# Batched multi-head cross-attention with output projection, residual and layer norm

A Trainium2 kernel in raw Bass, and a series of changes to it. Each change is traced through the code, then its result is given.

The kernel folds the query and key weights into `A` and the value and output weights into `M`. For each of 8 batches it walks 13 tiles of up to 128 (head, query) rows against 1444 keys in three chunks. TensorE writes scores, next-batch query projections and context transposes into five `ring` PSUM banks, transposes the exponentials into two `tbank` banks and sums the context product in `pv`. ScalarE takes the exponentials and the rounded high halves, VectorE the maxima, low halves, scaling and normalisation, GpSimd splits the context, and the sync and scalar queues move data. Counting semaphores order everything: `bank_of` fixes each bank's order of use, and `bank_free` makes TensorE await the last reader of the bank's previous content.

## The reference

~~~python
import numpy as np
import jax
import jax.numpy as jnp
def _softmax(x, axis=-1):
    return jax.nn.softmax(x, axis=axis)
def _gelu(x):
    return jax.nn.gelu(x, approximate=True)
def _silu(x):
    return jax.nn.silu(x)
def _sigmoid(x):
    return jax.nn.sigmoid(x)
def _layernorm(x, axis=-1, eps=1e-05):
    m = jnp.mean(x, axis=axis, keepdims=True)
    v = jnp.var(x, axis=axis, keepdims=True)
    return (x - m) / jnp.sqrt(v + eps)
def _scatter_add(tgt, idx, src, axis=0):
    return tgt.at[idx].add(src)
def _segment_sum(src, seg, n):
    return jax.ops.segment_sum(src, seg, n)
kernel_name = 'mk_xattn_seq_d1_seqx_r8_172d52'
def setup_inputs(seed: int=0):
    np.random.seed(seed)
    _w = jnp.asarray
    def _rec_inputs():
        import jax
        import jax.numpy as jnp
        _rk = jax.random.key(seed)
        x = 7.22e-05 + 1 * jax.random.normal(jax.random.fold_in(_rk, 1), (8, 100, 128), jnp.float32)
        _lenS = 100 - jax.random.randint(jax.random.fold_in(_rk, 7), (8,), 0, max(1, 100 // 4) + 1, jnp.int32)
        _lenS2 = 1444 - jax.random.randint(jax.random.fold_in(_rk, 8), (8,), 0, max(1, 1444 // 4) + 1, jnp.int32)
        _ctx_1024P = jax.random.normal(jax.random.fold_in(_rk, 11), (8, 16, 128), jnp.float32)
        _ctx_1024c = jax.random.dirichlet(jax.random.fold_in(_rk, 511), 0.3 * jnp.ones((16,), jnp.float32), (8, 1444))
        _ctx_1024t = jnp.einsum('bsk,bkd->bsd', _ctx_1024c, _ctx_1024P)
        _ctx_1024t = _ctx_1024t * jax.lax.rsqrt(jnp.mean(jnp.square(_ctx_1024t)) + 1e-12) * 0.953939
        ctx_1024 = 4.13588e-05 + 0.999923 * (_ctx_1024t + 0.3 * jax.random.normal(jax.random.fold_in(_rk, 611), (8, 1444, 128), jnp.float32))
        return (x, ctx_1024)
    x, ctx_1024 = _rec_inputs()
    def _L0_xattn_setup():
        import jax, jax.numpy as jnp
        import numpy as np
        N_HEAD, M_DIM, K_DIM, V_DIM = (16, 128, 64, 64)
        LN_EPS = 1e-05
        key = jax.random.key(seed)
        ks = jax.random.split(key, 10)
        B, L = (4, 256)
        q = jax.random.normal(ks[0], (B, L, M_DIM), dtype=jnp.float32)
        k = jax.random.normal(ks[1], (B, L, M_DIM), dtype=jnp.float32)
        v = jax.random.normal(ks[2], (B, L, M_DIM), dtype=jnp.float32)
        s = 1.0 / np.sqrt(M_DIM)
        W_qs = jax.random.normal(ks[3], (M_DIM, N_HEAD * K_DIM), dtype=jnp.float32) * s
        W_ks = jax.random.normal(ks[4], (M_DIM, N_HEAD * K_DIM), dtype=jnp.float32) * s
        W_vs = jax.random.normal(ks[5], (M_DIM, N_HEAD * V_DIM), dtype=jnp.float32) * s
        fc_w = jax.random.normal(ks[6], (N_HEAD * V_DIM, M_DIM), dtype=jnp.float32) * (1.0 / np.sqrt(N_HEAD * V_DIM))
        fc_b = jnp.zeros((M_DIM,), dtype=jnp.float32)
        ln_g = jnp.ones((M_DIM,), dtype=jnp.float32)
        ln_b = jnp.zeros((M_DIM,), dtype=jnp.float32)
        return {'q': q, 'k': k, 'v': v, 'W_qs': W_qs, 'W_ks': W_ks, 'W_vs': W_vs, 'fc_w': fc_w, 'fc_b': fc_b, 'ln_g': ln_g, 'ln_b': ln_b}
    _L0_xattn_all = _L0_xattn_setup()
    _L0_xattn_in = {k: v for k, v in _L0_xattn_all.items() if k in ('W_qs', 'W_ks', 'W_vs', 'fc_w', 'fc_b', 'ln_g', 'ln_b')}
    del _L0_xattn_all
    return {'x': x, 'ctx_1024': ctx_1024, 'L0_xattn_W_qs': _L0_xattn_in['W_qs'], 'L0_xattn_W_ks': _L0_xattn_in['W_ks'], 'L0_xattn_W_vs': _L0_xattn_in['W_vs'], 'L0_xattn_fc_w': _L0_xattn_in['fc_w'], 'L0_xattn_fc_b': _L0_xattn_in['fc_b'], 'L0_xattn_ln_g': _L0_xattn_in['ln_g'], 'L0_xattn_ln_b': _L0_xattn_in['ln_b']}
def reference(x, ctx_1024, L0_xattn_W_qs, L0_xattn_W_ks, L0_xattn_W_vs, L0_xattn_fc_w, L0_xattn_fc_b, L0_xattn_ln_g, L0_xattn_ln_b):
    import jax
    import jax.numpy as jnp
    def _L0_xattn_ref(q, k, v, W_qs, W_ks, W_vs, fc_w, fc_b, ln_g, ln_b):
        import jax, jax.numpy as jnp
        import numpy as np
        N_HEAD, M_DIM, K_DIM, V_DIM = (16, 128, 64, 64)
        LN_EPS = 1e-05
        B, Lq, _ = q.shape
        residual = q
        qh = (q @ W_qs).reshape(B, Lq, N_HEAD, K_DIM)
        kh = (k @ W_ks).reshape(B, k.shape[1], N_HEAD, K_DIM)
        vh = (v @ W_vs).reshape(B, v.shape[1], N_HEAD, V_DIM)
        temperature = np.power(K_DIM, 0.5).astype(np.float32)
        attn = jnp.einsum('bqhd,bkhd->bhqk', qh, kh) / temperature
        attn = jax.nn.softmax(attn, axis=-1)
        out = jnp.einsum('bhqk,bkhd->bqhd', attn, vh).reshape(B, Lq, N_HEAD * V_DIM)
        out = out @ fc_w + fc_b
        x = out + residual
        mu = jnp.mean(x, axis=-1, keepdims=True)
        var = jnp.mean(jnp.square(x - mu), axis=-1, keepdims=True)
        return (x - mu) * jax.lax.rsqrt(var + LN_EPS) * ln_g + ln_b
    x = _L0_xattn_ref(x, ctx_1024, ctx_1024, L0_xattn_W_qs, L0_xattn_W_ks, L0_xattn_W_vs, L0_xattn_fc_w, L0_xattn_fc_b, L0_xattn_ln_g, L0_xattn_ln_b)
    return x
_drawn_inputs = setup_inputs
def setup_inputs(seed=0):
    import zlib
    import numpy as np
    out = dict(_drawn_inputs(seed))
    spreads = {'L0_xattn_fc_b': (0.0, 0.1), 'L0_xattn_ln_g': (1.0, 0.2), 'L0_xattn_ln_b': (0.0, 0.1)}
    factors = {}
    for name, (base, spread) in spreads.items():
        noise = np.random.default_rng([zlib.crc32(name.encode()), seed]).standard_normal(out[name].shape)
        drawn = base * np.exp(spread * noise) if base else spread * noise
        out[name] = jnp.asarray(drawn.astype(out[name].dtype))
    for name, factor in factors.items():
        out[name] = (out[name] * factor).astype(out[name].dtype)
    return out
~~~

## The kernel

This version passes the check below.

~~~python
from contextlib import ExitStack
import concourse.bass as bass
from concourse import mybir
F32 = mybir.dt.float32
F32R = mybir.dt.float32r
ALU = mybir.AluOpType
ACT = mybir.ActivationFunctionType
AX = mybir.AxisListType
P = 128
HEADS = 16
WARM_UP = 8
KD = 64
TEMPERATURE = float(KD) ** 0.5
LN_EPS = 1e-5
SLOTS = 12
CHUNKS = 3
CS = SLOTS // CHUNKS
QG = 4
RING = 5
TBANKS = 2
GROUPS = [range(0, 3), range(3, 6), range(6, 9), range(9, 13)]
NG = len(GROUPS)
SIDE = {3: [("q", 0)], 4: [("proj", 0)], 5: [("ctxT", 0)], 6: [("q", 1)], 8: [("ctxT", 1)], 9: [("q", 2)],
        11: [("ctxT", 2)], 12: [("q", 3)]}
NEXT = ("q", "ctxT")
PREV = ("proj",)
def cross_attention(nc, x, ctx, w_q, w_k, w_v, fc_w, fc_b, ln_g, ln_b, out):
    B, Q, D = x.shape
    K = ctx.shape[1]
    V = fc_w.shape[1]
    ROWS = HEADS * Q
    TILES = -(-ROWS // P)
    PAIRS = HEADS * KD // P
    FULL, REST = divmod(K, SLOTS)
    assert D == P and V == P and Q <= P and REST == CS and TILES == GROUPS[-1].stop
    def keys_on(c):
        return FULL + 1 if c == 0 else FULL
    WIDTH = [CS * keys_on(c) for c in range(CHUNKS)]
    START = [sum(WIDTH[:c]) for c in range(CHUNKS)]
    assert sum(WIDTH) == K and max(WIDTH) <= 512
    def rows(t):
        return min(P, ROWS - P * t)
    def group_of(t):
        return next(g for g in range(NG) if t in GROUPS[g])
    def group_rows(g):
        return sum(rows(t) for t in GROUPS[g])
    NC = CHUNKS * TILES
    QBLOCKS = HEADS // QG
    QB = QG * Q
    def q_block_of(t):
        return (P * t + rows(t) - 1) // QB
    def step_entries(t):
        scores = [("s", t + 1, c) for c in range(CHUNKS)]
        side = [(kind, t, n) for kind, n in SIDE.get(t, [])]
        return side + scores if t == TILES - 1 else scores + side
    order = [e for t in range(TILES) for e in step_entries(t)]
    short = -len(order) % RING
    rounds = [RING] * ((len(order) - short * (RING - 1)) // RING) + [RING - 1] * short
    bank_of = dict(zip(order, [bank for r in rounds for bank in range(r)], strict=True))
    early = ([("xT", 0), ("wqT", 0), ("wkT", 0), ("A", 0), ("A", 1)] + [("ctxT", c) for c in range(CHUNKS)]
             + [("q", 0)] + [("s", 0, c) for c in range(CHUNKS)]
             + [("q", 1), ("wqT", 1), ("wkT", 1), ("A", 2), ("A", 3), ("q", 2), ("q", 3), ("xT", 1)])
    LATE = {0: [("wvT", 0), ("wvT", 1)], 1: [("M", 0), ("M", 1)], 2: [("M", 2), ("M", 3)]}
    late = [e for t in LATE for e in LATE[t]]
    PRODUCT = {}
    for g in range(NG):
        each = SLOTS // len(GROUPS[g])
        for i, t in enumerate(GROUPS[g]):
            PRODUCT[t] = range(each * i, each * i + each)
    EARLY = RING + TBANKS + 1
    early_bank = {e: n % EARLY for n, e in enumerate(early)}
    def copied(e):
        return sum(f[0] not in ("s", "q", "ctxT") for f in early[:early.index(e) + 1])
    with ExitStack() as stack:
        def sb(name, shape, dt=F32):
            return stack.enter_context(nc.sbuf_tensor(name, shape, dt))
        def sem(name):
            return stack.enter_context(nc.semaphore(name))
        ident = sb("ident", [P, P])
        recip_line = nc.dram_tensor("recip_line", [NG, 512], F32, kind="Internal").ap()
        zeros = sb("zeros", [P, P])
        one = sb("one", [P, 1, 1])
        ctx_in = sb("ctx_in", [P, SLOTS, P])
        ctx_hi = sb("ctx_hi", [P, SLOTS, P], F32R)
        ctx_lo = sb("ctx_lo", [P, SLOTS, P], F32R)
        ctxT_hi = sb("ctxT_hi", [P, 2, K], F32R)
        ctxT_lo = sb("ctxT_lo", [P, 2, K], F32R)
        q_hi = sb("q_hi", [P, TILES * P], F32R)
        q_lo = sb("q_lo", [P, TILES * P], F32R)
        weights = sb("weights", [P, 2, K])
        wt_hi = [sb(f"wt_hi{i}", [P, SLOTS, group_rows(2 + i)], F32R) for i in range(2)]
        wt_lo = [sb(f"wt_lo{i}", [P, SLOTS, group_rows(2 + i)], F32R) for i in range(2)]
        mx = sb("mx", [P, TILES, CHUNKS])
        neg_max = sb("neg_max", [P, TILES])
        row_sum = sb("row_sum", [P, TILES, CHUNKS])
        total = sb("total", [P, TILES])
        recip = sb("recip", [P, TILES])
        recip_rows = sb("recip_rows", [P, P * len(GROUPS[-1])])
        attended = sb("attended", [P, ROWS])
        A = sb("A", [P, HEADS, P])
        M = sb("M", [P, HEADS, P])
        xT = sb("xT", [P, B * Q])
        x_in = sb("x_in", [Q, B, P])
        x_res = sb("x_res", [Q, B, P])
        w_in = sb("w_in", [P, HEADS * KD])
        wk_in = sb("wk_in", [P, HEADS * KD])
        wT = sb("wT", [P, PAIRS, P])
        wkT = sb("wkT", [P, PAIRS, P])
        fc_in = sb("fc_in", [P, PAIRS, P])
        rows_in = sb("rows_in", [Q, 3, P])
        y = sb("y", [Q, P])
        y_sum, y_mean, squares = sb("y_sum", [Q, 1]), sb("y_mean", [Q, 1]), sb("squares", [Q, 1])
        centred = sb("centred", [Q, P])
        z = sb("z", [Q, B, P])
        var = sb("var", [Q, B])
        std = sb("std", [Q, B])
        unused = sb("unused", [Q, 1])
        rstd = sb("rstd", [Q, B])
        ring = [stack.enter_context(nc.psum_tensor(f"ring{i}", [P, 512], F32)) for i in range(RING)]
        tbank = [stack.enter_context(nc.psum_tensor(f"tbank{i}", [P, CS, P], F32)) for i in range(TBANKS)]
        pv = stack.enter_context(nc.psum_tensor("pv", [P, 512], F32))
        early_banks = ring + [bank[:, :, :].rearrange("p s r -> p (s r)") for bank in tbank] + [pv]
        ident_zeroed, ident_ready = sem("ident_zeroed"), sem("ident_ready")
        filler_set = sem("filler_set")
        x_loaded, wq_loaded, wk_loaded, wv_loaded = sem("x_loaded"), sem("wq_loaded"), sem("wk_loaded"), sem("wv_loaded")
        fc_loaded, rows_loaded, ctx_loaded = sem("fc_loaded"), sem("rows_loaded"), sem("ctx_loaded")
        zeros_set = sem("zeros_set")
        early_filled, early_copied = sem("early_filled"), sem("early_copied")
        late_filled, late_copied = sem("late_filled"), sem("late_copied")
        x_res_ready = sem("x_res_ready")
        scores_ready = sem("scores_ready")
        chunk_max = sem("chunk_max")
        max_ready = sem("max_ready")
        exp_done = sem("exp_done")
        wt_ready = sem("wt_ready")
        wt_hi_done = sem("wt_hi_done")
        wt_lo_done = sem("wt_lo_done")
        pv_done = sem("pv_done")
        total_ready = sem("total_ready")
        recip_ready = sem("recip_ready")
        recip_stored = sem("recip_stored")
        rows_spread = sem("rows_spread")
        attended_done = sem("attended_done")
        q_ready, q_hi_done, q_lo_done = sem("q_ready"), sem("q_hi_done"), sem("q_lo_done")
        ctxT_ready, ctxT_hi_done, ctxT_lo_done = sem("ctxT_ready"), sem("ctxT_hi_done"), sem("ctxT_lo_done")
        ctx_hi_done, ctx_lo_done = sem("ctx_hi_done"), sem("ctx_lo_done")
        proj_ready = sem("proj_ready")
        y_ready, mean_ready, centred_ready = sem("y_ready"), sem("mean_ready"), sem("centred_ready")
        squares_ready, z_ready = sem("squares_ready"), sem("z_ready")
        var_ready, std_ready, rstd_ready, result_ready, stored = sem("var_ready"), sem("std_ready"), sem("rstd_ready"), sem("result_ready"), sem("stored")
        def batches(eng, body):
            body(0, True, False)
            with eng.Fori(1, B - 1) as b:
                body(b, False, False)
            body(B - 1, False, True)
        def in_batch(kind, first, last):
            return not (first and kind in PREV) and not (last and kind in NEXT)
        def side_work(t, first, last):
            return [(kind, n) for kind, n in SIDE.get(t, []) if in_batch(kind, first, last)]
        def there(e, first, last):
            if e[0] == "s":
                return not (last and e[1] == TILES)
            return in_batch(e[0], first, last)
        def read_out(e, b):
            kind, t, n = e
            if kind == "s":
                return exp_done, b * NC + (CHUNKS * t + n + 1)
            if kind == "q":
                return q_lo_done, b * QBLOCKS + (QBLOCKS + n + 1)
            if kind == "ctxT":
                return ctxT_lo_done, b * CHUNKS + (CHUNKS + n + 1)
            return y_ready, b
        def early_read_out(e):
            if e[0] in ("s", "q", "ctxT"):
                n = e[2] if e[0] == "s" else e[1]
                return {"s": exp_done, "q": q_lo_done, "ctxT": ctxT_lo_done}[e[0]], n + 1
            return early_copied, copied(e)
        def bank_free(e, b, first, last):
            bank = bank_of[e]
            before = [f for f in order[:order.index(e)] if bank_of[f] == bank and there(f, first, last)]
            if before:
                return read_out(before[-1], b)
            if first:
                return early_read_out([f for f in early if early_bank[f] == bank][-1])
            return read_out([f for f in order if bank_of[f] == bank][-1], b - 1)
        block = stack.enter_context(nc.Block())
        def load_ctx(sp, b):
            sp.dma_start(ctx_in[0:FULL, :, :],
                         ctx[b, 0:SLOTS * FULL, :].rearrange("(p s) d -> p s d", s=SLOTS)).then_inc(ctx_loaded, 16)
            sp.dma_start(ctx_in[FULL:FULL + 1, 0:CS, :],
                         ctx[b, SLOTS * FULL:K, :].rearrange("(p s) d -> p s d", s=CS)).then_inc(ctx_loaded, 16)
        @block.sync
        def _(sp):
            sp.dma_start(x_in[:, :, :], x.rearrange("b q d -> q b d")).then_inc(x_loaded, 16)
            sp.dma_start(w_in[:, :], w_q).then_inc(wq_loaded, 16)
            sp.dma_start(fc_in[:, :, :], fc_w.rearrange("(n p) d -> p n d", p=P)).then_inc(fc_loaded, 16)
            sp.wait_ge(early_filled, copied(("wqT", 1)))
            sp.dma_start(w_in[:, :], w_v).then_inc(wv_loaded, 16)
            def spread_reciprocals(b, g, first):
                n = len(GROUPS[g])
                sp.wait_ge(recip_ready, b * NG + g + 1)
                sp.dma_start(recip_line[g, 0:P * n].rearrange("(p t) -> p t", t=n),
                             recip[:, GROUPS[g].start:GROUPS[g].stop]).then_inc(recip_stored, 16)
                sp.wait_ge(recip_stored, b * 16 * NG + 16 * (g + 1))
                if not (first and g == 0):
                    sp.wait_ge(attended_done, b * NG + g)
                sp.dma_start(recip_rows[:, 0:P * n], recip_line[g:g + 1, 0:P * n].broadcast_to([P, P * n]))\
                  .then_inc(rows_spread, 16)
            def body(b, first, last):
                if not last:
                    sp.wait_ge(ctx_lo_done, b * CHUNKS + CHUNKS)
                    sp.wait_ge(ctxT_ready, b * CHUNKS + CHUNKS)
                    load_ctx(sp, b + 1)
                for g in range(NG):
                    spread_reciprocals(b, g, first)
            batches(sp, body)
            sp.wait_ge(result_ready, B // 2)
            sp.dma_start(out[0:B // 2].rearrange("b q d -> q b d"), z[:, 0:B // 2, :]).then_inc(stored, 16)
            sp.wait_ge(result_ready, B)
            sp.dma_start(out[B // 2:B].rearrange("b q d -> q b d"), z[:, B // 2:B, :]).then_inc(stored, 16)
            sp.wait_ge(stored, 32)
        @block.gpsimd
        def _(pool):
            pool.memset(ident[:, :], 0.0).then_inc(ident_zeroed, 1)
            pool.wait_ge(ident_zeroed, 1)
            pool.affine_select(out=ident[:, :], in_=ident[:, :], compare_op=ALU.not_equal, fill=1.0, base=0,
                               pattern=[[-1, P]], channel_multiplier=1).then_inc(ident_ready, 1)
            pool.memset(one[:, :, :], 1.0).then_inc(filler_set, 1)
            for part in (q_hi, q_lo):
                pool.memset(part[:, ROWS:TILES * P].bitcast(F32), 0.0).then_inc(filler_set, 1)
            def body(b, first, last):
                if first:
                    pool.wait_ge(filler_set, 1)
                pool.wait_ge(ctx_loaded, b * 32 + 32)
                for c in range(CHUNKS):
                    part = (slice(0, keys_on(c)), slice(CS * c, CS * c + CS))
                    if not first:
                        pool.wait_ge(pv_done, b * NG * CHUNKS + (c + 1 - CHUNKS))
                    pool.tensor_tensor(ctx_hi[part], ctx_in[part],
                                       one[0:keys_on(c), :, :].broadcast_to([keys_on(c), CS, P]), ALU.mult).then_inc(ctx_hi_done, 1)
                    pool.wait_ge(ctx_hi_done, b * CHUNKS + c + 1)
                    pool.tensor_tensor(ctx_lo[part], ctx_in[part], ctx_hi[part].bitcast(F32), ALU.subtract)\
                        .then_inc(ctx_lo_done, 1)
                if first:
                    pool.wait_ge(x_loaded, 16)
                    pool.wait_ge(rows_loaded, 48)
                    pool.tensor_tensor(x_res[:, :, :], x_in[:, :, :],
                                       rows_in[:, 0:1, :].broadcast_to([Q, B, P]), ALU.add).then_inc(x_res_ready, 1)
            batches(pool, body)
        @block.tensor
        def _(pe):
            def scores(dst, parity, t, c):
                lhs = slice(P * t, P * t + P)
                keys = slice(START[c], START[c] + WIDTH[c])
                o = dst[:, 0:WIDTH[c]]
                pe.matmul(o, q_hi[:, lhs], ctxT_hi[:, parity, keys], start=True, stop=False)
                pe.matmul(o, q_hi[:, lhs], ctxT_lo[:, parity, keys], start=False, stop=False)
                pe.matmul(o, q_lo[:, lhs], ctxT_hi[:, parity, keys], start=False, stop=True).then_inc(scores_ready, 1)
            def transpose_ctx(dst, c):
                n = keys_on(c)
                for i in range(CS):
                    last = pe.transpose(dst[:, n * i:n * i + n], ctx_in[0:n, CS * c + i, :], ident[0:n, 0:n])
                last.then_inc(ctxT_ready, 1)
            def project_queries(dst, b, n):
                for i in range(QG):
                    last = pe.matmul(dst[:, Q * i:Q * i + Q], A[:, QG * n + i, :], xT[:, bass.ds(b * Q, Q)],
                                     start=True, stop=True)
                last.then_inc(q_ready, 1)
            def transpose_w(dst, source, n):
                for i in range(4):
                    pair = 4 * n + i
                    last = pe.transpose(dst[:, P * i:P * i + P], source[:, P * pair:P * pair + P], ident[:, :])
                return last
            def merge(dst, right, n):
                for i in range(4):
                    h = 8 * (n // 2) + 2 * i + n % 2
                    half = slice(KD * (h % 2), KD * (h % 2) + KD)
                    last = pe.matmul(dst[:, P * i:P * i + P], wT[half, h // 2, :], right[half, h // 2, :],
                                     start=True, stop=True)
                return last
            pe.wait_ge(zeros_set, 1)
            for _ in range(WARM_UP):
                pe.matmul(pv[:, 0:P], zeros[:, :], zeros[:, :], start=True, stop=True)
            pe.wait_ge(ident_ready, 1)
            for n, e in enumerate(early):
                dst = early_banks[early_bank[e]]
                if n >= EARLY:
                    pe.wait_ge(*early_read_out(early[n - EARLY]))
                kind = e[0]
                if kind == "xT":
                    pe.wait_ge(x_loaded, 16)
                    for i in range(B // 2):
                        last = pe.transpose(dst[:, Q * i:Q * i + Q], x_in[:, B // 2 * e[1] + i, :], ident[0:Q, 0:Q])
                    last.then_inc(early_filled, 1)
                elif kind in ("wqT", "wkT"):
                    pe.wait_ge(wq_loaded if kind == "wqT" else wk_loaded, 16)
                    transpose_w(dst, w_in if kind == "wqT" else wk_in, e[1]).then_inc(early_filled, 1)
                elif kind == "A":
                    pe.wait_ge(early_copied, copied(("wkT", e[1] // 2)))
                    merge(dst, wkT, e[1]).then_inc(early_filled, 1)
                elif kind == "ctxT":
                    pe.wait_ge(ctx_loaded, 32)
                    transpose_ctx(dst, e[1])
                elif kind == "q":
                    pe.wait_ge(early_copied, copied(("A", 2 * (e[1] // 2) + 1)))
                    project_queries(dst, 0, e[1])
                else:
                    pe.wait_ge(ctxT_lo_done, e[2] + 1)
                    pe.wait_ge(q_lo_done, 1)
                    pe.wait_ge(filler_set, 3)
                    scores(dst, 0, 0, e[2])
            def make_M(e):
                n = late.index(e)
                if n:
                    pe.wait_ge(late_copied, n)
                if e[0] == "wvT":
                    pe.wait_ge(wv_loaded, 16)
                    transpose_w(pv, w_in, e[1]).then_inc(late_filled, 1)
                else:
                    pe.wait_ge(fc_loaded, 16)
                    merge(pv, fc_in, e[1]).then_inc(late_filled, 1)
            def body(b, first, last):
                def next_scores(t, c):
                    e = ("s", t + 1, c)
                    dst = ring[bank_of[e]]
                    pe.wait_ge(*bank_free(e, b, first, last))
                    ahead = t == TILES - 1
                    tile, at = (0, b + 1) if ahead else (t + 1, b)
                    if c == 0:
                        pe.wait_ge(q_lo_done, at * 4 + q_block_of(tile) + 1)
                    if ahead:
                        pe.wait_ge(ctxT_lo_done, at * CHUNKS + c + 1)
                    scores(dst, at % 2, tile, c)
                def transpose_weights(t, c):
                    k = CHUNKS * t + c
                    n = keys_on(c)
                    dst = tbank[k % TBANKS]
                    pe.wait_ge(exp_done, b * NC + k + 1)
                    if first and k < TBANKS:
                        pe.wait_ge(early_copied, copied(early[-1]))
                        pe.wait_ge(q_lo_done, QBLOCKS)
                    else:
                        pe.wait_ge(wt_lo_done, b * NC + (k - TBANKS + 1 if k >= TBANKS else -((NC - 1 - k) % TBANKS)))
                    for i in range(CS):
                        at = START[c] + n * i
                        done = pe.transpose(dst[0:n, i, :], weights[:, t % 2, at:at + n], ident[:, :])
                    done.then_inc(wt_ready, 1)
                def side(t, kind, n):
                    dst = ring[bank_of[kind, t, n]]
                    pe.wait_ge(*bank_free((kind, t, n), b, first, last))
                    if kind == "q":
                        project_queries(dst, b + 1, n)
                    elif kind == "ctxT":
                        pe.wait_ge(ctx_loaded, b * 32 + 64)
                        transpose_ctx(dst, n)
                    else:
                        pe.wait_ge(attended_done, b * NG)
                        project_out(dst, 0, HEADS)
                def context_product(t):
                    g = group_of(t)
                    if first and g == 0:
                        return
                    slots = PRODUCT[t]
                    for s in slots:
                        c = s // CS
                        if s == slots.start or s % CS == 0:
                            pe.wait_ge(wt_lo_done, b * NC + CHUNKS * (GROUPS[g].start - 1) + c + 1)
                            if g == 1:
                                pe.wait_ge(ctx_lo_done, b * CHUNKS + c + 1)
                        if s == 0 and not (first and g == 1):
                            pe.wait_ge(attended_done, b * NG + g - 1)
                        product(g - 1 if g else NG - 1, s)
                for t in range(TILES):
                    ahead = not (last and t == TILES - 1)
                    if t == TILES - 1:
                        for kind, n in side_work(t, first, last):
                            side(t, kind, n)
                    for c in range(CHUNKS):
                        if ahead:
                            next_scores(t, c)
                        transpose_weights(t, c)
                        if first and t in LATE and c < len(LATE[t]):
                            make_M(LATE[t][c])
                    if t < TILES - 1:
                        for kind, n in side_work(t, first, last):
                            side(t, kind, n)
                    context_product(t)
            def product(g, s):
                n = keys_on(s // CS)
                w = group_rows(g)
                hi, lo = wt_hi[g % 2][0:n, s, 0:w], wt_lo[g % 2][0:n, s, 0:w]
                pe.matmul(pv[:, 0:w], ctx_hi[0:n, s, :], hi, start=(s == 0), stop=False)
                pe.matmul(pv[:, 0:w], ctx_lo[0:n, s, :], hi, start=False, stop=False)
                done = pe.matmul(pv[:, 0:w], ctx_hi[0:n, s, :], lo, start=False, stop=(s == SLOTS - 1))
                if s % CS == CS - 1:
                    done.then_inc(pv_done, 1)
            def project_out(dst, h0, h1):
                for h in range(h0, h1):
                    done = pe.matmul(dst[0:Q, 0:V], attended[:, Q * h:Q * h + Q], M[:, h, :],
                                     start=(h == 0), stop=(h == HEADS - 1))
                if h1 == HEADS:
                    done.then_inc(proj_ready, 1)
            batches(pe, body)
            for c in range(CHUNKS):
                pe.wait_ge(wt_lo_done, B * NC - CHUNKS + c + 1)
                if c == 0:
                    pe.wait_ge(attended_done, B * NG - 1)
                for s in range(CS * c, CS * c + CS):
                    product(NG - 1, s)
            pe.wait_ge(exp_done, B * NC)
            pe.wait_ge(y_ready, B - 1)
            early_heads = P * GROUPS[-1].start // Q
            project_out(ring[1], 0, early_heads)
            pe.wait_ge(attended_done, B * NG)
            project_out(ring[1], early_heads, HEADS)
        @block.scalar
        def _(act):
            act.dma_start(wk_in[:, :], w_k).then_inc(wk_loaded, 16)
            load_ctx(act, 0)
            for n, row in enumerate((fc_b, ln_g, ln_b)):
                act.dma_start(rows_in[:, n, :], row.rearrange("(a d) -> a d", a=1).broadcast_to([Q, P]))\
                  .then_inc(rows_loaded, 16)
            def exp_chunk(src, b, t, c):
                act.activation(weights[:, t % 2, START[c]:START[c] + WIDTH[c]], src[:, 0:WIDTH[c]], ACT.Exp,
                               bias=neg_max[:, t:t + 1], accum_out=row_sum[:, t, c:c + 1]).then_inc(exp_done, 1)
            def q_high(src, b, n):
                act.wait_ge(q_ready, b * 4 + n + 1)
                act.activation(q_hi[:, QB * n:QB * n + QB], src[:, 0:QB], ACT.Copy).then_inc(q_hi_done, 1)
            def ctxT_high(src, b, c):
                act.wait_ge(ctxT_ready, b * CHUNKS + c + 1)
                act.activation(ctxT_hi[:, b % 2, START[c]:START[c] + WIDTH[c]], src[:, 0:WIDTH[c]], ACT.Copy)\
                   .then_inc(ctxT_hi_done, 1)
            for n, e in enumerate(early):
                src = early_banks[early_bank[e]]
                if e[0] == "q":
                    q_high(src, 0, e[1])
                elif e[0] == "ctxT":
                    ctxT_high(src, 0, e[1])
                elif e[0] == "s":
                    if e[2] == 0:
                        act.wait_ge(max_ready, 1)
                    exp_chunk(src, 0, 0, e[2])
            def side(b, t, first, last):
                for kind, n in side_work(t, first, last):
                    src = ring[bank_of[kind, t, n]]
                    if kind == "q":
                        q_high(src, b + 1, n)
                    elif kind == "ctxT":
                        ctxT_high(src, b + 1, n)
            def body(b, first, last):
                for t in range(TILES):
                    g = group_of(t)
                    r = rows(t)
                    at = P * (t - GROUPS[g].start)
                    if t == TILES - 1:
                        side(b, t, first, last)
                    for c in range(CHUNKS):
                        k = CHUNKS * t + c
                        n = keys_on(c)
                        act.wait_ge(wt_ready, b * NC + k + 1)
                        if not (first and g < 2):
                            act.wait_ge(pv_done, (b * NG + (g - 2)) * CHUNKS + c + 1)
                        act.activation(wt_hi[g % 2][0:n, CS * c:CS * c + CS, at:at + r],
                                       tbank[k % TBANKS][0:n, :, 0:r], ACT.Copy).then_inc(wt_hi_done, 1)
                    if not (last and t == TILES - 1):
                        tile, bb = (0, b + 1) if t == TILES - 1 else (t + 1, b)
                        act.wait_ge(max_ready, bb * TILES + tile + 1)
                        for c in range(CHUNKS):
                            e = ("s", t + 1, c)
                            src = ring[bank_of[e]]
                            if tile == 0:
                                act.wait_ge(wt_ready, bb * NC + (c + 1 - CHUNKS))
                            exp_chunk(src, bb, tile, c)
                    if t < TILES - 1:
                        side(b, t, first, last)
            batches(act, body)
            act.activation(unused[:, :], one[0:Q, 0, :], ACT.Sqrt)
            act.wait_ge(var_ready, B)
            act.activation(std[:, :], var[:, :], ACT.Sqrt).then_inc(std_ready, 1)
        @block.vector
        def _(dve):
            def chunk_maximum(src, b, t, c):
                dve.wait_ge(scores_ready, b * NC + (CHUNKS * t + c + 1))
                dve.tensor_reduce(mx[:, t, c:c + 1], src[:, 0:WIDTH[c]], AX.X, ALU.max).then_inc(chunk_max, 1)
            def tile_maximum(b, t):
                dve.wait_ge(chunk_max, b * NC + CHUNKS * (t + 1))
                dve.tensor_reduce(neg_max[:, t:t + 1], mx[:, t, :], AX.X, ALU.max, negate=True)\
                   .then_inc(max_ready, 1)
            def q_low(src, b, n):
                part = slice(QB * n, QB * n + QB)
                dve.wait_ge(q_hi_done, b * 4 + n + 1)
                dve.tensor_tensor(q_lo[:, part], src[:, 0:QB], q_hi[:, part].bitcast(F32), ALU.subtract)\
                   .then_inc(q_lo_done, 1)
            def ctxT_low(src, b, c):
                part = slice(START[c], START[c] + WIDTH[c])
                dve.wait_ge(ctxT_hi_done, b * CHUNKS + c + 1)
                dve.tensor_tensor(ctxT_lo[:, b % 2, part], src[:, 0:WIDTH[c]],
                                  ctxT_hi[:, b % 2, part].bitcast(F32), ALU.subtract).then_inc(ctxT_lo_done, 1)
            def attend(b, g):
                w = group_rows(g)
                at = P * GROUPS[g].start
                dve.wait_ge(pv_done, (b * NG + g) * CHUNKS + CHUNKS)
                dve.wait_ge(rows_spread, b * NG * 16 + (g + 1) * 16)
                n = len(GROUPS[g])
                by_tile = recip_rows[:, 0:P * n].rearrange("p (r t) -> p t r", t=n)
                full = w // P
                done = dve.tensor_tensor(attended[:, at:at + P * full].rearrange("p (t r) -> p t r", t=full),
                                         pv[:, 0:P * full].rearrange("p (t r) -> p t r", t=full),
                                         by_tile[:, 0:full, :], ALU.mult)
                if w > P * full:
                    done = dve.tensor_tensor(attended[:, at + P * full:at + w], pv[:, P * full:w],
                                             by_tile[:, full, 0:w - P * full], ALU.mult)
                done.then_inc(attended_done, 1)
            def normalise(src, b, count):
                dve.wait_ge(proj_ready, count)
                dve.scalar_tensor_tensor(y[:, :], src[0:Q, 0:V], 1.0, x_res[:, b, :], ALU.mult, ALU.add,
                                         accum_out=y_sum[:, :]).then_inc(y_ready, 1)
                dve.wait_ge(y_ready, count)
                dve.tensor_scalar(y_mean[:, :], y_sum[:, :], 1.0 / V, None, ALU.mult).then_inc(mean_ready, 1)
                dve.wait_ge(mean_ready, count)
                dve.tensor_scalar(centred[:, :], y[:, :], y_mean[:, 0:1], None, ALU.subtract).then_inc(centred_ready, 1)
                dve.wait_ge(centred_ready, count)
                dve.scalar_tensor_tensor(y[:, :], centred[:, :], 1.0, centred[:, :], ALU.mult, ALU.mult,
                                         accum_out=squares[:, :]).then_inc(squares_ready, 1)
                dve.tensor_tensor(z[:, b, :], centred[:, :], rows_in[:, 1, :], ALU.mult).then_inc(z_ready, 1)
                dve.wait_ge(squares_ready, count)
                dve.tensor_scalar(var[:, bass.ds(b, 1)], squares[:, :], 1.0 / V, LN_EPS, ALU.mult, ALU.add)\
                   .then_inc(var_ready, 1)
            def copy_w(dst, src, n):
                return dve.tensor_copy(dst[:, 4 * n:4 * n + 4, :], src[:, :].rearrange("p (h d) -> p h d", h=4))
            def copy_merged(dst, src, n, scale):
                h = 8 * (n // 2) + n % 2
                return dve.tensor_scalar(dst[:, h:h + 7:2, :], src[:, :].rearrange("p (h d) -> p h d", h=4),
                                         scale, None, ALU.mult)
            def copy_late(e):
                dve.wait_ge(late_filled, late.index(e) + 1)
                copy = copy_w(wT, pv, e[1]) if e[0] == "wvT" else copy_merged(M, pv, e[1], 1.0)
                copy.then_inc(late_copied, 1)
            dve.memset(zeros[:, :], 0.0).then_inc(zeros_set, 1)
            for n, e in enumerate(early):
                src = early_banks[early_bank[e]]
                if e[0] == "q":
                    q_low(src, 0, e[1])
                elif e[0] == "ctxT":
                    ctxT_low(src, 0, e[1])
                elif e[0] == "s":
                    chunk_maximum(src, 0, 0, e[2])
                    if e[2] == CHUNKS - 1:
                        tile_maximum(0, 0)
                else:
                    dve.wait_ge(early_filled, copied(e))
                    if e[0] == "xT":
                        w = B // 2 * Q
                        copy = dve.tensor_copy(xT[:, w * e[1]:w * e[1] + w], src[:, 0:w])
                    elif e[0] == "A":
                        copy = copy_merged(A, src, e[1], 1.0 / TEMPERATURE)
                    else:
                        copy = copy_w(wT if e[0] == "wqT" else wkT, src, e[1])
                    copy.then_inc(early_copied, 1)
            def side(b, t, first, last):
                for step in [t - 1, t] if t == TILES - 1 else [t - 1] if t else []:
                    for kind, n in side_work(step, first, last):
                        src = ring[bank_of[kind, step, n]]
                        if kind == "q":
                            q_low(src, b + 1, n)
                        elif kind == "ctxT":
                            ctxT_low(src, b + 1, n)
                        else:
                            normalise(src, b - 1, b)
            def body(b, first, last):
                for t in range(TILES):
                    g = group_of(t)
                    r = rows(t)
                    at = P * (t - GROUPS[g].start)
                    if t == GROUPS[g].start:
                        if g > 1:
                            attend(b, g - 2)
                        elif not first:
                            attend(b - 1, g + NG - 2)
                    def next_maximum(c):
                        if last and t == TILES - 1:
                            return
                        tile, bb = (0, b + 1) if t == TILES - 1 else (t + 1, b)
                        chunk_maximum(ring[bank_of["s", t + 1, c]], bb, tile, c)
                        if c == CHUNKS - 1:
                            tile_maximum(bb, tile)
                    def low_half(c):
                        k = CHUNKS * t + c
                        n = keys_on(c)
                        hi = wt_hi[g % 2][0:n, CS * c:CS * c + CS, at:at + r]
                        dve.wait_ge(wt_hi_done, b * NC + k + 1)
                        dve.tensor_tensor(wt_lo[g % 2][0:n, CS * c:CS * c + CS, at:at + r],
                                          tbank[k % TBANKS][0:n, :, 0:r], hi.bitcast(F32), ALU.subtract)\
                           .then_inc(wt_lo_done, 1)
                    next_maximum(0)
                    next_maximum(1)
                    low_half(0)
                    if first and t in LATE:
                        copy_late(LATE[t][0])
                    if t == TILES - 1:
                        side(b, t, first, last)
                    next_maximum(2)
                    low_half(1)
                    if first and t in LATE:
                        copy_late(LATE[t][1])
                    if t < TILES - 1:
                        side(b, t, first, last)
                    low_half(2)
                    if t == GROUPS[g].stop - 1:
                        tiles = slice(GROUPS[g].start, GROUPS[g].stop)
                        dve.wait_ge(exp_done, b * NC + CHUNKS * GROUPS[g].stop)
                        dve.tensor_reduce(total[:, tiles], row_sum[:, tiles, :], AX.X, ALU.add).then_inc(total_ready, 1)
                        dve.wait_ge(total_ready, b * NG + g + 1)
                        dve.reciprocal(recip[:, tiles], total[:, tiles]).then_inc(recip_ready, 1)
                if first:
                    dve.wait_ge(x_res_ready, 1)
            batches(dve, body)
            attend(B - 1, NG - 2)
            attend(B - 1, NG - 1)
            normalise(ring[1], B - 1, B)
            dve.wait_ge(z_ready, B)
            dve.wait_ge(std_ready, 1)
            dve.reciprocal(rstd[:, :], std[:, :]).then_inc(rstd_ready, 1)
            dve.wait_ge(rstd_ready, 1)
            for b in range(B):
                dve.scalar_tensor_tensor(z[:, b, :], z[:, b, :], rstd[:, b:b + 1], rows_in[:, 2, :],
                                         ALU.mult, ALU.add).then_inc(result_ready, 1)
_INS = ["x", "ctx_1024", "L0_xattn_W_qs", "L0_xattn_W_ks", "L0_xattn_W_vs", "L0_xattn_fc_w", "L0_xattn_fc_b",
        "L0_xattn_ln_g", "L0_xattn_ln_b"]
def kernel(**inputs):
    import numpy as _np
    import concourse.bacc as _bacc
    from concourse import mybir as _mybir
    from concourse.bass_utils import run_bass_kernel_spmd as _run
    nc = _bacc.Bacc("TRN2", target_bir_lowering=False, num_devices=1)
    arrays, args = {}, []
    for name in _INS:
        a = _np.ascontiguousarray(inputs[name])
        arrays[f"in_{name}_dram"] = a
        args.append(nc.dram_tensor(f"in_{name}_dram", a.shape, _mybir.dt.from_np(a.dtype), kind="ExternalInput").ap())
    shape = inputs["x"].shape
    args.append(nc.dram_tensor("out_0_dram", shape, _mybir.dt.float32, kind="ExternalOutput").ap())
    cross_attention(nc, *args)
    r = _run(nc, [arrays], core_ids=[0])
    return r.results[0]["out_0_dram"]
~~~

## The check

Each version is built for the chip and then run in the instruction-level simulator with its race detector on. The run must end, and the outputs must be finite and agree with the reference within bounds. A version can fail by a data race (a PSUM bank conflict among them), a semaphore race, a deadlock, NaN or inf, wrong values, a read of memory that it has not written, or a refusal by the build. The simulator fills memory that was never written with NaN and refuses most reads of bytes that still belong to an earlier tile.

## Change 1, to the kernel above

~~~diff
--- before.py
+++ after.py
@@ -597,14 +597,11 @@
                     low_half(0)
                     if first and t in LATE:
                         copy_late(LATE[t][0])
-                    if t == TILES - 1:
-                        side(b, t, first, last)
                     next_maximum(2)
                     low_half(1)
                     if first and t in LATE:
                         copy_late(LATE[t][1])
-                    if t < TILES - 1:
-                        side(b, t, first, last)
+                    side(b, t, first, last)
                     low_half(2)
                     if t == GROUPS[g].stop - 1:
                         tiles = slice(GROUPS[g].start, GROUPS[g].stop)
~~~

The change gives the vector engine's `side` one place for all tiles, after `low_half(1)`, so on the last tile it now follows `next_maximum(2)`. Two things are to be checked: whether each `ring` bank read by `q_low` and `ctxT_low` stays intact until that later read, and whether the `scores_ready` count awaited in `next_maximum(2)` is reachable without any `ctxT_lo_done` increment from that `side` call.

On tile 12 `side` reads `("ctxT", 11, 2)` from `ring[3]` and `("q", 12, 3)` from `ring[0]`. The next owner of `ring[3]` is `("s", 13, 2)`, for which `bank_free` awaits `ctxT_lo_done` 6 in batch 0. The next owner of `ring[0]` is batch 1's `("s", 1, 0)`, which awaits `q_lo_done` 8. The early work and the calls on tiles 4 to 10 bring these counts to 5 and 7, so only the moved call supplies the sixth and the eighth. Both banks stay intact until it reads them, and earlier tiles keep their place.

On tile 12 TensorE issues `scores` for chunks 0 and 1, which bring `scores_ready` from 39 to 41. Before chunk 2 it waits for `ctxT_lo_done` 6. VectorE passes `next_maximum(0)`, `next_maximum(1)` and `low_half(0)`, and then `next_maximum(2)` waits for `scores_ready` 42.

The `ctxT_low` that would make the sixth increment now stands behind that wait, after `low_half(1)`. The 42nd score chunk stands behind the sixth increment. TensorE and VectorE block each other for good.

Verdict: it deadlocks.

Result: the version deadlocked.

~~~text
DeadlockException: Deadlock detected!
simulate(): machine quiescent with 14 timeline(s) still parked — deadlock:
  Core 0: PE waits for DVE, DVE waits for PE.
  The program has branches, so an instruction said to be still to come may never run.
  Core 0: PE is stuck at I-962 (EventSemaphore, just before kernel.py:256): ctxT_lo_done (Sem134) is 5 and must be >= 6. DVE I-3475 (TensorTensor, kernel.py:497) would add 1, but comes 3 instructions after I-3469, where DVE is stuck; 3 more instructions would add to it.
  Core 0: DVE is stuck at I-3469 (TensorReduce,
~~~

## Change 2, to the kernel above

~~~diff
--- before.py
+++ after.py
@@ -67,8 +67,7 @@
         each = SLOTS // len(GROUPS[g])
         for i, t in enumerate(GROUPS[g]):
             PRODUCT[t] = range(each * i, each * i + each)
-    EARLY = RING + TBANKS + 1
-    early_bank = {e: n % EARLY for n, e in enumerate(early)}
+    early_bank = {e: n % RING for n, e in enumerate(early)}
     def copied(e):
         return sum(f[0] not in ("s", "q", "ctxT") for f in early[:early.index(e) + 1])
     with ExitStack() as stack:
@@ -119,7 +118,6 @@
         ring = [stack.enter_context(nc.psum_tensor(f"ring{i}", [P, 512], F32)) for i in range(RING)]
         tbank = [stack.enter_context(nc.psum_tensor(f"tbank{i}", [P, CS, P], F32)) for i in range(TBANKS)]
         pv = stack.enter_context(nc.psum_tensor("pv", [P, 512], F32))
-        early_banks = ring + [bank[:, :, :].rearrange("p s r -> p (s r)") for bank in tbank] + [pv]
         ident_zeroed, ident_ready = sem("ident_zeroed"), sem("ident_ready")
         filler_set = sem("filler_set")
         x_loaded, wq_loaded, wk_loaded, wv_loaded = sem("x_loaded"), sem("wq_loaded"), sem("wk_loaded"), sem("wv_loaded")
@@ -283,9 +281,9 @@
                 pe.matmul(pv[:, 0:P], zeros[:, :], zeros[:, :], start=True, stop=True)
             pe.wait_ge(ident_ready, 1)
             for n, e in enumerate(early):
-                dst = early_banks[early_bank[e]]
-                if n >= EARLY:
-                    pe.wait_ge(*early_read_out(early[n - EARLY]))
+                dst = ring[early_bank[e]]
+                if n >= RING:
+                    pe.wait_ge(*early_read_out(early[n - RING]))
                 kind = e[0]
                 if kind == "xT":
                     pe.wait_ge(x_loaded, 16)
@@ -336,10 +334,7 @@
                     n = keys_on(c)
                     dst = tbank[k % TBANKS]
                     pe.wait_ge(exp_done, b * NC + k + 1)
-                    if first and k < TBANKS:
-                        pe.wait_ge(early_copied, copied(early[-1]))
-                        pe.wait_ge(q_lo_done, QBLOCKS)
-                    else:
+                    if k >= TBANKS or not first:
                         pe.wait_ge(wt_lo_done, b * NC + (k - TBANKS + 1 if k >= TBANKS else -((NC - 1 - k) % TBANKS)))
                     for i in range(CS):
                         at = START[c] + n * i
@@ -431,7 +426,7 @@
                 act.activation(ctxT_hi[:, b % 2, START[c]:START[c] + WIDTH[c]], src[:, 0:WIDTH[c]], ACT.Copy)\
                    .then_inc(ctxT_hi_done, 1)
             for n, e in enumerate(early):
-                src = early_banks[early_bank[e]]
+                src = ring[early_bank[e]]
                 if e[0] == "q":
                     q_high(src, 0, e[1])
                 elif e[0] == "ctxT":
@@ -538,7 +533,7 @@
                 copy.then_inc(late_copied, 1)
             dve.memset(zeros[:, :], 0.0).then_inc(zeros_set, 1)
             for n, e in enumerate(early):
-                src = early_banks[early_bank[e]]
+                src = ring[early_bank[e]]
                 if e[0] == "q":
                     q_low(src, 0, e[1])
                 elif e[0] == "ctxT":
@@ -577,14 +572,13 @@
                             attend(b, g - 2)
                         elif not first:
                             attend(b - 1, g + NG - 2)
-                    def next_maximum(c):
-                        if last and t == TILES - 1:
-                            return
-                        tile, bb = (0, b + 1) if t == TILES - 1 else (t + 1, b)
-                        chunk_maximum(ring[bank_of["s", t + 1, c]], bb, tile, c)
-                        if c == CHUNKS - 1:
-                            tile_maximum(bb, tile)
-                    def low_half(c):
+                    for c in range(CHUNKS):
+                        if not (last and t == TILES - 1):
+                            tile, bb = (0, b + 1) if t == TILES - 1 else (t + 1, b)
+                            src = ring[bank_of["s", t + 1, c]]
+                            chunk_maximum(src, bb, tile, c)
+                            if c == CHUNKS - 1:
+                                tile_maximum(bb, tile)
                         k = CHUNKS * t + c
                         n = keys_on(c)
                         hi = wt_hi[g % 2][0:n, CS * c:CS * c + CS, at:at + r]
@@ -592,20 +586,10 @@
                         dve.tensor_tensor(wt_lo[g % 2][0:n, CS * c:CS * c + CS, at:at + r],
                                           tbank[k % TBANKS][0:n, :, 0:r], hi.bitcast(F32), ALU.subtract)\
                            .then_inc(wt_lo_done, 1)
-                    next_maximum(0)
-                    next_maximum(1)
-                    low_half(0)
-                    if first and t in LATE:
-                        copy_late(LATE[t][0])
-                    if t == TILES - 1:
-                        side(b, t, first, last)
-                    next_maximum(2)
-                    low_half(1)
-                    if first and t in LATE:
-                        copy_late(LATE[t][1])
-                    if t < TILES - 1:
-                        side(b, t, first, last)
-                    low_half(2)
+                        if c == 0:
+                            side(b, t, first, last)
+                        elif first and t in LATE:
+                            copy_late(LATE[t][c - 1])
                     if t == GROUPS[g].stop - 1:
                         tiles = slice(GROUPS[g].start, GROUPS[g].stop)
                         dve.wait_ge(exp_done, b * NC + CHUNKS * GROUPS[g].stop)
~~~

The change confines the early work to the `ring` banks, drops the matching early waits before `tbank` writes, and reorders `side` and `copy_late` in the vector engine's chunk loop. Two things are to be checked: whether the `early[n - RING]` waits and `bank_free` cover each bank's last early reader, and whether tensor-engine waits on `late_copied` and `wt_lo_done` can be met in the new order.

`early` has 20 entries on five banks, and each from `n = 5` on waits for `early_read_out(early[n - RING])`, the bank's previous entry. Left unawaited are entries 15 to 19: `("A", 2)`, `("A", 3)`, `("q", 2)`, `("q", 3)` and `("xT", 1)`, on `ring[0]` to `ring[4]`. The first five entries of `order` take those banks, and `bank_free` gives them `early_copied` 8 and 9, `q_lo_done` 3 and 4, and `early_copied` 10. No early entry touches `tbank`, so in batch 0 the transposes with `k < TBANKS` have no early read of their bank to await. All of these reads are covered.

`transpose_weights` for chunk 2 awaits `3t + 1` low halves, the last being chunk 0 of its own tile. VectorE does that one after `chunk_maximum` for chunk 0, whose scores TensorE has already issued. In `make_M`, the chunk 1 entry waits for the copy of the chunk 0 entry. That copy follows the chunk 1 low half, whose transpose precedes this wait on TensorE. The last copy of a tile needs no later tile's work, and the first `product` into `pv`, on tile 3, follows a transpose that awaits `wt_lo_done` 10, which VectorE reaches after the last of these copies. On tile 12, `side` follows chunk 0 and supplies `ctxT_lo_done` 6 without needing `("s", 13, 2)`.

Verdict: it passes the check.

Result: the version passed the check.

## Change 3, to the kernel above

~~~diff
--- before.py
+++ after.py
@@ -20,8 +20,8 @@
 TBANKS = 2
 GROUPS = [range(0, 3), range(3, 6), range(6, 9), range(9, 13)]
 NG = len(GROUPS)
-SIDE = {3: [("q", 0)], 4: [("proj", 0)], 5: [("ctxT", 0)], 6: [("q", 1)], 8: [("ctxT", 1)], 9: [("q", 2)],
-        11: [("ctxT", 2)], 12: [("q", 3)]}
+SIDE = {2: [("q", 0)], 4: [("proj", 0)], 5: [("ctxT", 0)], 6: [("q", 1)], 7: [("ctxT", 1)], 8: [("q", 2)],
+        9: [("ctxT", 2)], 11: [("q", 3)]}
 NEXT = ("q", "ctxT")
 PREV = ("proj",)
 def cross_attention(nc, x, ctx, w_q, w_k, w_v, fc_w, fc_b, ln_g, ln_b, out):
@@ -55,7 +55,7 @@
         return side + scores if t == TILES - 1 else scores + side
     order = [e for t in range(TILES) for e in step_entries(t)]
     short = -len(order) % RING
-    rounds = [RING] * ((len(order) - short * (RING - 1)) // RING) + [RING - 1] * short
+    rounds = [RING - 1] * short + [RING] * ((len(order) - short * (RING - 1)) // RING)
     bank_of = dict(zip(order, [bank for r in rounds for bank in range(r)], strict=True))
     early = ([("xT", 0), ("wqT", 0), ("wkT", 0), ("A", 0), ("A", 1)] + [("ctxT", c) for c in range(CHUNKS)]
              + [("q", 0)] + [("s", 0, c) for c in range(CHUNKS)]
@@ -593,8 +593,8 @@
                                           tbank[k % TBANKS][0:n, :, 0:r], hi.bitcast(F32), ALU.subtract)\
                            .then_inc(wt_lo_done, 1)
                     next_maximum(0)
+                    low_half(0)
                     next_maximum(1)
-                    low_half(0)
                     if first and t in LATE:
                         copy_late(LATE[t][0])
                     if t == TILES - 1:
~~~

The change moves several `SIDE` entries to earlier tiles, puts the short bank rounds first, and runs `low_half(0)` before `next_maximum(1)`. Two things are to be checked: whether all current-batch `scores` reads of a `q_hi`/`q_lo` block precede its overwrite for the next batch, and whether `bank_free` under the new `bank_of` awaits each bank's last reader without a circular wait.

Blocks are 400 columns wide and tiles 128, so tile 3 (384 to 511) is the last reader of block 0, tile 6 of block 1, tile 9 of block 2 and tile 12 of block 3. Step `t` issues the scores of tile `t + 1`, and for `t` below 12 its `side` follows them. Those tiles are issued at steps 2, 5, 8 and 11, and the projections stand at 2, 6, 8 and 11. `q_high` awaits `q_ready`, and the Trainium skill's TensorE page says matmuls complete in program order. Every old read therefore precedes the overwrite.

With three rounds of four first, a score entry on a bank last held by scores awaits `exp_done` of an earlier tile. `("q", 2, 0)` on `ring[1]` is read on tile 3, and its successor `("s", 5, 0)` is issued at step 4. `("ctxT", 9, 2)` on `ring[4]` is read on tile 10, ahead of `("s", 12, 1)` at step 11. Each other `side` entry up to step 8 likewise has its successor two steps later. `proj` awaits `exp_done` `39b + 3`, from the previous batch's end. `("s", 13, 2)` awaits `("s", 12, 1)`, so tile 12's `side` feeds only the next batch. `low_half(0)` needs nothing later on TensorE than chunk 0's transpose, so no wait closes a circle.

Verdict: it passes the check.

Result: the version passed the check.
